# A change to a kernel

A Trainium2 kernel in raw Bass. Each change is traced through the code before it is run; then its result is given, and at the end why.

## The inputs

From the reference program:

~~~python
kernel_name = 'mk_macaron_d2_jaxref_r8_3435a4'
~~~

The reference program's inputs, by name, type and shape:

~~~text
L0_attn_x: float32 [16, 256, 128]
L0_attn_wq: float32 [128, 1024]
L0_attn_wk_down: float32 [128, 64]
L0_attn_wv_down: float32 [128, 64]
L0_attn_wk_up: float32 [32, 128]
L0_attn_wv_up: float32 [32, 128]
L0_attn_wo: float32 [1024, 128]
L0_ffn_router_w: float32 [8, 128]
L0_ffn_expert_fc: float32 [8, 128, 512]
L0_ffn_expert_proj: float32 [8, 128, 512]
L1_attn_Wq: float32 [128, 128]
L1_attn_Wk: float32 [128, 32]
L1_attn_Wv: float32 [128, 32]
L1_attn_Wo: float32 [128, 128]
L1_ffn_router_w: float32 [32, 128]
L1_ffn_router_bias: float32 [32]
L1_ffn_gate_w: float32 [32, 128, 128]
L1_ffn_up_w: float32 [32, 128, 128]
L1_ffn_down_w: float32 [32, 128, 128]
L1_ffn_sgate_w: float32 [512, 128]
L1_ffn_sup_w: float32 [512, 128]
L1_ffn_sdown_w: float32 [128, 512]
~~~

## The kernel

This version passes the check below. Parts that the changes do not touch are left out, as marked.

~~~python
import numpy as np
import concourse.bass as bass
from concourse import mybir
from contextlib import ExitStack
F32, F16, BF16, I32, U32 = (mybir.dt.float32, mybir.dt.float16, mybir.dt.bfloat16, mybir.dt.int32,
                            mybir.dt.uint32)
ALU = mybir.AluOpType
ACT = mybir.ActivationFunctionType
AX = mybir.AxisListType
P = 128
D = 128
TOKENS = 4096
NT = TOKENS // P
GT = 4
NG = NT // GT
GC = GT * P
EPS = 1e-5
SX, SW, SP = 2.0 ** 8, 2.0 ** 8, 2.0 ** 10
# ... lines 19 to 35 left out
BATCH = 16
# ... lines 37 to 39 left out
        self.sem, self.base = sem, 0
    def at(self, n):
        return self.sem, n + self.base
def stepped(eng, steps, body, unroll=4):
# ... lines 44 to 54 left out
def is_static(s):
    return isinstance(s, int)
def wait(eng, signal, n):
    if not is_static(n) or n > 0:
        eng.wait_ge(*signal.at(n))
def build(nc, a, out, phases=None):
    phases = phases or PHASES
    ctx = ExitStack()
    with ctx:
# ... lines 64 to 67 left out
        X = sb("X", [P, NT * D], F32)
        XH = sb("XH", [P, NT * 2 * D], F16)
        XT = sb("XT", [P, NG * 2 * GC], F16)
        XH4 = XH[:, :].rearrange("p (t h d) -> p t h d", h=2, d=D)
        FC = [sb(f"FC{i}", [P, L0.E * 512], F16) for i in range(2)]
        PJ = [sb(f"PJ{i}", [P, L0.E * 512], F16) for i in range(2)]
# ... lines 74 to 81 left out
        IDH = sb("IDH", [P, P], F16)
# ... lines 83 to 97 left out
        BTAB = sb("BTAB", [1, 2 * P], I32)
        DST = sb("DST", [P, NT * 4], F32)
        DSI = [sb(f"DSI{i}", [P, NT * 4], I32) for i in range(3)]
        ROW = sb("ROW", [P, NT * 4], I32)
        W4 = sb("W4", [P, NT, 4], F32)
# ... lines 103 to 106 left out
        def area(shape, dt, start=None):
            if start is not None:
                area_at[0] = start
            n = int(np.prod(shape))
            words = n if dt == F32 else -(-n // 2)
            v = AREA[:, area_at[0]:area_at[0] + words]
            area_at[0] += words
            assert area_at[0] <= AREA_WORDS
            v = v if dt == F32 else v.bitcast(dt)
            if len(shape) == 2:
                v = v.rearrange("p (a b) -> p a b", b=shape[1])
            if len(shape) == 3:
                v = v.rearrange("p (a b c) -> p a b c", b=shape[1], c=shape[2])
            return v
# ... lines 121 to 141 left out
        NM = area([2, 4], F32)
# ... lines 143 to 147 left out
        WOH = area([HEADS * D], F32)
        WLAT = [area([KV * D], F32) for _ in range(2)]
        WUPS = [area([P], F32) for _ in range(2)]
        WKV = [area([KV * D], F32) for _ in range(2)]
        AW = [area([352], F16, 0), area([352], F16)]
        AO = [area([D], F16) for _ in range(2)]
        COS, SIN = (area([2, 160], F32) for _ in range(2))
        MASKR = area([4], F32)
        LNSP = area([1], F32)
        RT = area([2, 160], F32)
# ... lines 158 to 171 stand in the diff
        OTB = area([2 * P], F16)
        WST = PF1[:, 0, 0:352 + P]
        STG = area([2, 2048], F32, 2048)
        PS = ctx.enter_context(nc.psum_tensor("PS", [P, 8, 512], F32))
        def banks(b, n=1):
            return PS[:, b:b + n, :].rearrange("p b c -> p (b c)")
        for L in (L0, L1):
            L.xs = nc.dram_tensor(f"slots_{L.tag}", [L.blocks * P, 2 * D], F16, kind="Internal").ap()
            L.ys = nc.dram_tensor(f"results_{L.tag}", [L.blocks * P, D], F32, kind="Internal").ap()
        x_loaded, bias_loaded = signal("x_loaded"), signal("bias_loaded")
# ... lines 182 to 205 left out
        for name, (hi, lo), n in (("fc", FC, 4096), ("pj", PJ, 4096), ("rw0", RW["top1"], L0.E),
# ... lines 207 to 213 left out
        def product3(psum, lhs, rhs, start=True, stop=True, **kw):
            nc.tensor.matmul(psum, lhs[0], rhs[0], start=start, stop=False, **kw)
            nc.tensor.matmul(psum, lhs[0], rhs[1], start=False, stop=False, **kw)
            return nc.tensor.matmul(psum, lhs[1], rhs[0], start=False, stop=stop, **kw)
        def setup_sync(sp):
            sp.dma_start(X[:, :].rearrange("p (t d) -> p t d", d=D),
                         a["x"].rearrange("(t p) d -> p t d", p=P)).then_inc(x_loaded.sem, 16)
            sp.dma_start(BIAS[:, :], a["bias"]).then_inc(bias_loaded.sem, 16)
            for n, (src, hi, lo, m) in enumerate(splits):
                if n >= 2:
                    sp.wait_ge(*w_lo.at(n - 1))
                sp.dma_start(STG[:, n % 2, :m], src).then_inc(staged[n % 2].sem, 16)
# ... lines 226 to 230 left out
        def setup_pool(pool):
# ... lines 232 to 244 left out
            nc.gpsimd.tensor_copy(IDH[:, :], IDF[:, :]).then_inc(consts.sem, 1)
        def setup_scalar(act):
            for n, (src, hi, lo, m) in enumerate(splits):
                act.wait_ge(*staged[n % 2].at(16 * (n // 2 + 1)))
                nc.scalar.activation(hi, STG[:, n % 2, :m], ACT.Copy, scale=SW).then_inc(w_hi.sem, 1)
        def setup_vector(dve):
            nc.vector.memset(XST[:, 0, :], 0.0).then_inc(zeros.sem, 1)
            for n, (src, hi, lo, m) in enumerate(splits):
                dve.wait_ge(*w_hi.at(n + 1))
                nc.vector.scalar_tensor_tensor(out=lo, in0=STG[:, n % 2, :m], scalar=SW, in1=hi,
                                               op0=ALU.mult, op1=ALU.subtract).then_inc(w_lo.sem, 1)
        class Chain:
            def __init__(self, eng, sig, n=0):
                self.eng, self.sig, self.n = eng, sig, n
            def __call__(self, ins):
                self.n += 1
                ins.then_inc(self.sig.sem, 1)
                self.eng.wait_ge(*self.sig.at(self.n))
        def ln_vector(dve):
            dve.wait_ge(*consts.at(CONSTS))
            with dve.Fori(0, NG) as g:
                for j in range(GT):
                    nc.vector.bn_stats(STAT[:, bass.ds(g * GT + j, 1), :].rearrange("p a b -> p (a b)"),
                                       X[:, bass.ds((g * GT + j) * D, D)]).then_inc(ln_step.sem, 1)
            dve.wait_ge(*ln_step.at(NT))
# ... lines 270 to 277 left out
            nc.vector.tensor_tensor(VAR[:, :], VAR[:, :], TMPS[:, :], ALU.add).then_inc(ln_var.sem, 1)
            dve.wait_ge(*ln_rstd.at(1))
            link(nc.vector.tensor_scalar(RSTD[:, :], RSTD[:, :], SX, None, ALU.mult))
            with dve.Fori(0, NG // 2) as i:
# ... lines 282 to 288 left out
                for u in range(2):
                    g = i * 2 + u
                    dve.wait_ge(*ln_hi.at(g + 1))
                    nc.vector.tensor_tensor(XH4[:, bass.ds(g * GT, GT), 1, :],
                                            LNT[:, u, :].rearrange("p (t d) -> p t d", d=D),
                                            XH4[:, bass.ds(g * GT, GT), 0, :], ALU.subtract).then_inc(ln_lo.sem, 1)
# ... lines 295 to 298 left out
        def ln_scalar(act):
            with act.Fori(0, NG // 2) as i:
                for u in range(2):
                    g = i * 2 + u
                    act.wait_ge(*ln_norm.at(g + 1))
                    nc.scalar.activation(XH4[:, bass.ds(g * GT, GT), 0, :],
                                         LNT[:, u, :].rearrange("p (t d) -> p t d", d=D),
                                         ACT.Copy).then_inc(ln_hi.sem, 1)
                for u in range(2):
                    act.wait_ge(*ln_tr.at(i * 2 + u + 1))
                    nc.scalar.activation(XT[:, bass.ds((i * 2 + u) * 2 * GC, 2 * GC)],
                                         banks(u).bitcast(F16), ACT.Copy).then_inc(ln_xt[u].sem, 1)
        def ln_tensor(pe):
            pe.wait_ge(*consts.at(CONSTS))
            def turn(i):
                for u in range(2):
                    pe.wait_ge(*ln_lo.at(i * 2 + u + 1))
                    wait(pe, ln_xt[u], i)
                    bank = banks(u).bitcast(F16)
                    for h in range(2):
                        for j in range(GT):
                            t = (i * 2 + u) * GT + j
                            ins = nc.tensor.transpose(bank[:, (h * GT + j) * P:(h * GT + j + 1) * P],
                                                      XH[:, bass.ds((t * 2 + h) * D, D)], IDH[:, :])
                    ins.then_inc(ln_tr.sem, 1)
# ... lines 324 to 346 left out
        def route_vector(dve, L):
            E, K, ET = L.E, L.K, L.ET
# ... lines 349 to 369 left out
            if L is L1:
                nc.vector.tensor_tensor(ex, lg, M8[:, :, 0:1].to_broadcast([P, NT, E]),
                                        ALU.subtract).then_inc(rt_shift.sem, 1)
                nc.vector.tensor_tensor(W4[:, :, :], M8[:, :, 0:4], M8[:, :, 0:1].to_broadcast([P, NT, 4]),
                                        ALU.subtract).then_inc(rt_shift.sem, 1)
# ... lines 375 to 380 left out
            else:
                link(nc.vector.tensor_tensor(SLOT[:, :ET], OH[0][:, :ET], OH[1][:, :ET], ALU.add))
                link(nc.vector.tensor_tensor(PICK[:, :ET], OH[2][:, :ET], OH[3][:, :ET], ALU.add))
                nc.vector.tensor_tensor(MH[:, :ET], SLOT[:, :ET], PICK[:, :ET], ALU.add).then_inc(rt_choice.sem, 1)
# ... lines 385 to 439 left out
        def route_scalar(act, L):
            if L is L1:
                ex = EX[:, :L.ET]
                for n, v in enumerate((ex, W4[:, :, :])):
                    act.wait_ge(*rt_shift.at(n + 1))
                    nc.scalar.activation(v, v, ACT.Exp).then_inc(rt_exp.sem, 1)
        def carry_wait():
            nc.gpsimd.tensor_tensor(SPARE[0:1, :], HALFNEG[0:1, 0:1], HALFNEG[0:1, 0:1], ALU.add)
        def dispatch_pool(pool, L):
# ... lines 449 to 451 left out
            def turn(i):
                for u in range(2):
                    g = i * 2 + u
                    wait(pool, dp_sent[u], i * (16 * GK))
                    nc.gpsimd.tensor_copy(XST[:, u, :], XH[:, bass.ds(g * GT * 2 * D, GT * 2 * D)]
                                          ).then_inc(dp_stage.sem, 1)
                    nc.gpsimd.tensor_copy(RST[:, u, :GK], ROW[:, bass.ds(g * GK, GK)]).then_inc(dp_stage.sem, 1)
                    pool.wait_ge(*dp_stage.at(g * 2 + 2))
                    carry_wait()
                    for j in range(GT):
                        for k in range(L.K):
                            nc.gpsimd.indirect_dma_start(
                                out=L.xs, out_offset=bass.IndirectOffsetOnAxis(
                                    ap=RST[:, u, j * L.K + k:j * L.K + k + 1], axis=0),
                                in_=XST[:, u, j * 2 * D:(j + 1) * 2 * D], in_offset=None
                            ).then_inc(dp_sent[u].sem, 16)
# ... lines 468 to 495 left out
        def shared_scalar(act):
            def group(g, v):
                for j in range(SC):
# ... lines 499 to 502 left out
                    nc.scalar.activation(HA[:, (j % 2) * GC:(j % 2 + 1) * GC], banks(j % 2), ACT.Silu,
                                         scale=1.0 / (SX * SW)).then_inc(sh_silu.sem, 1)
# ... lines 505 to 510 left out
        def shared_vector(dve):
            def add(g):
# ... lines 513 to 559 left out
        def blocks_tensor(pe, L):
# ... lines 561 to 603 left out
            def experts(s, u):
                r = regs[u % 2]
                src = BTAB[0:1, s * L.J:(s + 1) * L.J] if is_static(s) else BTAB[0:1, bass.ds(s * L.J, L.J)]
# ... lines 607 to 609 left out
            def step(s, u):
# ... lines 611 to 613 left out
                before = held.get("ex")
                if not is_static(s) and u == 0:
                    before = [nc.tensor.snap(x, min_val=0, max_val=L.E - 1) for x in regs[1]]
                if is_static(s) and s == L.steps - 4:
                    before = [nc.tensor.snap(x, min_val=0, max_val=L.E - 1) for x in regs[1]]
# ... lines 619 to 680 left out
        def combine_pool(pool, L):
# ... lines 682 to 684 left out
            def turn(i):
                for u in range(2):
                    g = i * 2 + u
                    wait(pool, cb_add[u], i)
                    nc.gpsimd.tensor_copy(RST[:, u, :GK], ROW[:, bass.ds(g * GK, GK)]).then_inc(cb_stage.sem, 1)
                    pool.wait_ge(*cb_stage.at(g + 1))
                    carry_wait()
                    for c in range(GK):
                        nc.gpsimd.indirect_dma_start(
                            out=YG[:, u, c * D:(c + 1) * D], out_offset=None, in_=L.ys,
                            in_offset=bass.IndirectOffsetOnAxis(ap=RST[:, u, c:c + 1], axis=0)
                        ).then_inc(cb_got[u].sem, 16)
            first_peeled(pool, NG // 2, turn)
        def combine_vector(dve, L):
            GK = GT * L.K
            with dve.Fori(0, NG // 2) as i:
                for u in range(2):
                    g = i * 2 + u
                    dve.wait_ge(*cb_got[u].at((i + 1) * (16 * GK)))
                    if L.K == 1:
                        x = X[:, bass.ds(g * GC, GC)]
                        nc.vector.scalar_tensor_tensor(out=x, in0=YG[:, u, :GC], scalar=L.YC, in1=x, op0=ALU.mult,
                                                       op1=ALU.add).then_inc(cb_add[u].sem, 1)
# ... lines 708 to 738 left out
        def attn0_sync(sp):
            for dst, name in ((WQT, "wqT"), (WOH, "woh"), (WLAT[0][0:LAT], "wkdT"), (WLAT[1][0:LAT], "wvdT"),
                              (WUPS[0][0:LAT], "wku"), (WUPS[1][0:LAT], "wvu")):
                sp.dma_start(dst, a[name]).then_inc(a_w.sem, 16)
# ... lines 743 to 748 left out
        def attn0_tensor(pe):
# ... lines 750 to 781 left out
            def scores(g, u):
# ... lines 783 to 786 left out
                for i in range(2):
                    for q in range(2):
                        at = q * P
                        nc_, first = (q + 1) * P, q * P
# ... lines 791 to 809 left out
            def values(g, u):
                s = g * 8 + u
                pe.wait_ge(*a_plo.at(s + 1))
                if not (is_static(s) and s == 0):
                    pe.wait_ge(*a_olo.at(s))
                t = g * 4 + u // 4 * 2
                for i in range(2):
                    for k in range(2):
                        x = [XH[:, bass.ds(((t + k) * 2 + n) * D, D)] for n in range(2)]
                        c = i * 3 * P + k * 2 * P
                        w = (2 - k) * P
                        ins = product3(banks(5)[:, i * 256 + k * P:i * 256 + k * P + w], x,
                                       [PTB[n][:, s_par(u), c:c + w] for n in range(2)], k == 0, k == 1)
                ins.then_inc(a_o.sem, 1)
            def project(g, u):
                s = g * 8 + u
                pe.wait_ge(*a_olo.at(s + 1))
                b = g * 2 + u // 4
                if u % 4 == 0 and not (is_static(b) and b < 2):
                    pe.wait_ge(*a_add.at(b - 1))
                for i in range(2):
                    h = u % 4 * 2 + i
                    for q in range(2):
                        ins = product3(banks(6 + u // 4)[:, q * D:(q + 1) * D],
                                       [OB[n][:, s_par(u), i * 256 + q * P:i * 256 + (q + 1) * P] for n in range(2)],
                                       [BH[n][:, h * D:(h + 1) * D] for n in range(2)],
                                       h == 0 and q == 0, h == HEADS - 1, skip_group_check=True)
                ins.then_inc(a_out.sem, 1)
# ... lines 838 to 865 left out
        def attn0_scalar(act):
# ... lines 867 to 871 left out
            for n, w in enumerate((AH, BH)):
                nc.scalar.activation(w[0][:, :], banks(3 + 2 * n, 2), ACT.Copy, scale=SW).then_inc(a_whi.sem, 1)
# ... lines 874 to 880 left out
            def exp(g, u):
                s = g * 8 + u
                act.wait_ge(*a_mx.at(s + 1))
                if not (is_static(s) and s < 2):
                    act.wait_ge(*a_tr.at(s - 1))
                for i in range(2):
                    for q in range(2):
                        o = PF[:, s_par(u), (i * 3 + q) * P:(i * 3 + 2 * q + 1) * P]
                        ins = nc.scalar.activation(o, banks(1 + i)[:, q * P:(2 * q + 1) * P], ACT.Exp,
                                                   bias=NM[:, s_par(u), i * 2 + q:i * 2 + q + 1], scale=SCALE0,
                                                   accum_out=RS[:, s_par(u), i * 2 + q:i * 2 + q + 1])
                ins.then_inc(a_ex.sem, 1)
            def phi(g, u):
                s = g * 8 + u
                act.wait_ge(*a_tr.at(s + 1))
                if not (is_static(s) and s < 2):
                    act.wait_ge(*a_o.at(s - 1))
                nc.scalar.activation(PTB[0][:, s_par(u), :].rearrange("p (i c) -> p i c", i=2),
                                     PS[:, 3:5, 0:3 * P], ACT.Copy, scale=SP).then_inc(a_phi.sem, 1)
# ... lines 900 to 918 left out
        def attn0_vector(dve):
            for n, w in enumerate((AH, BH)):
                dve.wait_ge(*a_whi.at(n + 1))
                nc.vector.scalar_tensor_tensor(out=w[1][:, :], in0=banks(3 + 2 * n, 2), scalar=SW, in1=w[0][:, :],
                                               op0=ALU.mult, op1=ALU.subtract).then_inc(a_wlo.sem, 1)
            def zlo(g, u):
                s = g * 8 + u
                dve.wait_ge(*a_zhi.at(s + 1))
                nc.vector.scalar_tensor_tensor(out=ZB[1][:, s_par(u), :], in0=banks(0), scalar=1.0 / SW,
                                               in1=ZB[0][:, s_par(u), :], op0=ALU.mult, op1=ALU.subtract
                                               ).then_inc(a_zlo.sem, 1)
            def row_max(g, u):
# ... lines 931 to 935 left out
                nc.vector.reduce_max(nm[:, :, 0], PS[:, 1:3, 0:P], axis=AX.X)
                nc.vector.reduce_max(nm[:, :, 1], PS[:, 1:3, P:3 * P], axis=AX.X).then_inc(a_step.sem, 1)
                dve.wait_ge(*a_step.at(2 * s + 1))
                nc.vector.tensor_scalar(NM[:, s_par(u), :], NM[:, s_par(u), :], -SCALE0, None, ALU.mult
                                        ).then_inc(a_mx.sem, 1)
            def norm(g, u):
                s = g * 8 + u
                dve.wait_ge(*a_ex.at(s + 1))
                nc.vector.reciprocal(RS[:, s_par(u), :], RS[:, s_par(u), :]).then_inc(a_step.sem, 1)
                dve.wait_ge(*a_step.at(2 * s + 2))
                for i in range(2):
                    for q in range(2):
                        o = PF[:, s_par(u), (i * 3 + q) * P:(i * 3 + 2 * q + 1) * P]
                        ins = nc.vector.tensor_scalar(o, o, RS[:, s_par(u), i * 2 + q:i * 2 + q + 1], None, ALU.mult)
                ins.then_inc(a_nm.sem, 1)
            def plo(g, u):
# ... lines 952 to 954 left out
                nc.vector.scalar_tensor_tensor(out=PTB[1][:, s_par(u), :].rearrange(two, i=2),
                                               in0=PS[:, 3:5, 0:3 * P], scalar=SP,
                                               in1=PTB[0][:, s_par(u), :].rearrange(two, i=2),
                                               op0=ALU.mult, op1=ALU.subtract).then_inc(a_plo.sem, 1)
            def olo(g, u):
                s = g * 8 + u
                dve.wait_ge(*a_ohi.at(s + 1))
                nc.vector.scalar_tensor_tensor(out=OB[1][:, s_par(u), :], in0=banks(5), scalar=1.0 / SP,
                                               in1=OB[0][:, s_par(u), :], op0=ALU.mult, op1=ALU.subtract
                                               ).then_inc(a_olo.sem, 1)
            def add(g, u):
                dve.wait_ge(*a_out.at(g * 8 + u + 1))
                x = X[:, bass.ds((g * 2 + u // 4) * 2 * D, 2 * D)]
                nc.vector.scalar_tensor_tensor(out=x, in0=banks(6 + u // 4)[:, 0:2 * D], scalar=1.0 / (SX * SW),
                                               in1=x, op0=ALU.mult, op1=ALU.add).then_inc(a_add.sem, 1)
            def step(g, u):
# ... lines 971 to 977 left out
                if exists(s):
                    norm(g, u)
                if exists(s - 1):
                    plo(*back(g, u, 1))
                if u % 4 == 3 and exists(s - 4):
                    add(*back(g, u, 4))
            zlo(0, 0)
            attention_steps(dve, step)
            add(AS // 8 - 1, 7)
        ATTN0_COUNTS = {a_w: 96, a_cst: 3, a_kv: 1, a_kvc: 1, a_prod: 1, a_whi: 2, a_wlo: 2, a_add: BATCH,
                        a_step: 2 * AS}
        ATTN0_COUNTS.update({s: AS for s in (a_z, a_zhi, a_zlo, a_s, a_mx, a_ex, a_nm, a_tr, a_phi, a_plo, a_o,
# ... lines 990 to 1007 stand in the diff
                sp.dma_start(dst, a[name]).then_inc(b_w.sem, 16)
        def attn1_pool(pool):
            pool.wait_ge(*ln_lo.at(NG))
            for n, (buf, v) in enumerate([(q[:, :, :], 0.0) for q in QP] + [(KP[:, :, :, :], 0.0),
                                                                            (MASKR[:, :], 1.0), (LNSP, LOGSP)]):
                nc.gpsimd.memset(buf, v).then_inc(b_cst.sem, 1)
            ones = VP[:, :, :].rearrange("p t (g c) -> p t g c", c=17)[:, :, :, 8]
            nc.gpsimd.memset(ones, 1.0).then_inc(b_cst.sem, 1)
            pool.wait_ge(*b_cst.at(8))
            nc.gpsimd.memset(KP[:, :, :, 24], MSCALE).then_inc(b_cst.sem, 1)
            nc.gpsimd.affine_select(out=MASKR[:, :], in_=MASKR[:, :], compare_op=ALU.is_ge, fill=0.0, base=0,
                                    pattern=[[-32, 4]], channel_multiplier=1).then_inc(b_cst.sem, 1)
            pool.wait_ge(*b_cst.at(10))
# ... lines 1021 to 1191 stand in the diff
                dve.wait_ge(*b_whi.at(n + 1))
# ... lines 1193 to 1259 stand in the diff
        ATTN1_COUNTS.update({s: 4 * NT for s in (b_s, b_max, b_st, b_exp, b_phi, b_plo, b_pv)})
        def moe_counts(L):
            g = NG // 2
            c = {logits: NG, rt_step: route_steps(L), rt_choice: 1, rt_pos: 1, rt_bex: 1, rt_brow: 1, rt_tab: 1,
                 rt_row: 1, dp_stage: 2 * NG, bl_tr: L.steps, bl_xt: L.steps, bl_up: L.steps, bl_act: L.steps,
                 bl_h: L.steps, bl_hi: L.steps, bl_lo: L.steps, bl_dn: L.steps, bl_y: L.steps, cb_stage: NG}
            for u in range(2):
                c.update({dp_sent[u]: 16 * GT * L.K * g, bl_st[u]: 8 * L.steps, cb_got[u]: 16 * GT * L.K * g,
                          cb_add[u]: g})
            for u in range(4):
                c[bl_load[u]] = 4 * L.steps
            if L is L1:
                c.update({rt_shift: 2, rt_exp: 2, sh_gu: NT, sh_silu: NT, sh_h: NT, sh_hi: NT, sh_lo: NT,
                          sh_y: NG, sh_add: NG, cb_step: 3 * NG})
            return c
        def counts(ph):
# ... lines 1276 to 1280 left out
            if ph == "attn1":
                c.update(ATTN1_COUNTS)
            return c
        every = [s for s in {**LN_COUNTS, **moe_counts(L0), **moe_counts(L1), **ATTN0_COUNTS,
                               **ATTN1_COUNTS}]
        def each_phase(run):
# ... lines 1287 to 1289 left out
            for ph in phases:
# ... lines 1291 to 1297 left out
                if ph == "attn1":
                    ready = [(b_oadd.sem, b_oadd.base)]
# ... lines 1300 to 1302 left out
        def _(sp):
# ... lines 1304 to 1316 left out
            sp.dma_start(out.rearrange("(t p) d -> p t d", p=P),
                         X[:, :].rearrange("p (t d) -> p t d", d=D)).then_inc(written.sem, 16)
# ... lines 1319 to 1443 left out
~~~

## The check

Each version is built for the chip and then run in the instruction-level simulator with its race detector on. The run must end, and the outputs must be finite and agree with the reference within bounds. A version can fail by a data race, a semaphore race, a deadlock, NaN or inf, wrong values, a read of memory that it has not written, or a refusal by the build. The simulator fills memory that was never written with NaN and refuses most reads of bytes that still belong to an earlier tile.

## Change 1, to the kernel above

~~~diff
--- before.py
+++ after.py
@@ -158,14 +158,13 @@
         RF = area([2, 160], F32)
         QP = [area([16, 32], F16) for _ in range(4)]
         KP = area([4, 4, 32], F16)
-        KTB = area([4, 256], F16)
-        KB = area([2, 4, 1024], F16)
+        KTB = area([2, 512], F16)
         VP = area([NT, 68], F16)
         QT1, QT2 = (area([2, 512], F16) for _ in range(2))
         MX = area([2, 16], F32)
         PF1 = area([2, 1024], F32)
         PB1 = [area([2, 1024], F16) for _ in range(2)]
-        OS = area([2, 16 * 17], F32)
+        OS = area([16 * 17], F32)
         ON = area([16, 8], F32)
         RC = area([16], F32)
         ONB = [area([P], F16) for _ in range(2)]
@@ -990,18 +989,18 @@
                                              a_ohi, a_olo, a_out)})
         MSCALE = 2.0 ** 14
         SCALE1 = float(D) ** -0.5 / (SX * SX)
-        def tile_exists(t):
-            return not is_static(t) or 0 <= t < NT
+        bank1 = banks(1).bitcast(F16)
+        KB = [w[:, :].rearrange("p (r k) -> p r k", r=4) for w in (*FC, *PJ)]
+        def tile_exists(i, c):
+            return not is_static(i) or 0 <= c < NT
         def tile_turns(eng, turn):
-            for t in range(-3, 4):
-                turn(t, t % 4)
-            with eng.Fori(1, NT // 4 - 1) as i:
-                for u in range(4):
-                    turn(i * 4 + u, u)
-            for t in range(NT - 4, NT + 1):
-                turn(t, t % 4)
-        def batch_of(t, u):
-            return t // 2 if is_static(t) else (t - u) // 2 + u // 2
+            for c in range(-4, 4):
+                turn(0, c)
+            with eng.Fori(0, (NT - 8) // 8) as i:
+                for c in range(4, 12):
+                    turn(i, c)
+            for c in range(NT - 4, NT + 2):
+                turn(0, c)
         def attn1_sync(sp):
             for dst, name in ((WST[:, 0:352], "aqkv"), (WST[:, 352:], "awo"),
                               (COS[:, :, :], "acos"), (SIN[:, :, :], "asin")):
@@ -1021,171 +1020,167 @@
             nc.gpsimd.affine_select(out=MASKR[:, :], in_=MASKR[:, :], compare_op=ALU.is_ge, fill=0.0, base=31,
                                     pattern=[[32, 4]], channel_multiplier=-1).then_inc(b_cst.sem, 1)
             pool.wait_ge(*b_cst.at(11))
-            def pack(t, u):
+            def pack(i, c):
+                t = i * 8 + c
                 wait(pool, b_rope, t + 1)
                 wait(pool, b_ktr, t)
                 wait(pool, b_q2tr, t - 3)
                 carry_wait()
-                rf = RF[:, u % 2, :]
+                rf, qp = RF[:, c % 2, :], QP[c % 4]
                 q8 = rf[:, 0:P].rearrange("p (h c) -> p h c", c=8)
-                k8 = rf[:, P:160].rearrange("p (g c) -> p g c", c=8)
-                nc.gpsimd.tensor_copy(QP[u][:, :, 0:8], q8).then_inc(b_pstep.sem, 1)
-                nc.gpsimd.tensor_copy(QP[u][:, :, 8:16], q8)
-                nc.gpsimd.memset(QP[u][:, :, 24], 0.0)
-                for r in range(4):
-                    nc.gpsimd.tensor_copy(KP[:, :, r, 0:8], k8)
-                    ins = nc.gpsimd.tensor_copy(KP[:, :, r, 16:24], k8)
-                ins.then_inc(b_pstep.sem, 1)
-                wait(pool, b_pstep, 2 * t + 2)
+                k8 = rf[:, P:160].rearrange("p (g c) -> p g c", c=8).unsqueeze(2).to_broadcast([P, 4, 4, 8])
+                nc.gpsimd.tensor_copy(qp[:, :, 0:8], q8)
+                nc.gpsimd.tensor_copy(qp[:, :, 8:16], q8)
+                nc.gpsimd.memset(qp[:, :, 24], 0.0)
+                nc.gpsimd.tensor_copy(KP[:, :, :, 0:8], k8)
+                nc.gpsimd.tensor_copy(KP[:, :, :, 16:24], k8).then_inc(b_pstep.sem, 1)
+                wait(pool, b_pstep, t + 1)
                 carry_wait()
-                nc.gpsimd.tensor_tensor(QP[u][:, :, 16:24], q8, QP[u][:, :, 0:8], ALU.subtract)
-                for r in range(4):
-                    ins = nc.gpsimd.tensor_tensor(KP[:, :, r, 8:16], k8, KP[:, :, r, 0:8], ALU.subtract)
-                ins.then_inc(b_pack.sem, 1)
-            def masks(t, u):
-                b = batch_of(t, u)
-                wait(pool, b_kt, t + 1)
-                wait(pool, b_st, 4 * t - 12)
-                carry_wait()
-                for r in range(4):
-                    ins = nc.gpsimd.tensor_scalar(KB[:, u // 2, r, :], KTB[:, :, :].rearrange("p g k -> p (g k)"),
-                                                  MASKR[:, r:r + 1], None, ALU.mult)
-                ins.then_inc(b_kb.sem, 1)
-            def turn(t, u):
-                if tile_exists(t + 3):
-                    pack(t + 3, (u + 3) % 4)
-                    if u % 2 == 0:
-                        masks(t + 3, (u + 3) % 4)
+                nc.gpsimd.tensor_tensor(qp[:, :, 16:24], q8, qp[:, :, 0:8], ALU.subtract)
+                nc.gpsimd.tensor_tensor(KP[:, :, :, 8:16], k8, KP[:, :, :, 0:8], ALU.subtract
+                                        ).then_inc(b_pack.sem, 1)
+            def turn(i, c):
+                if tile_exists(i, c + 4):
+                    pack(i, c + 4)
             tile_turns(pool, turn)
         def attn1_tensor(pe):
             pe.wait_ge(*b_wlo.at(2))
             pe.wait_ge(*b_cst.at(11))
             for u in range(2):
                 pe.wait_ge(*ln_xt[u].at(NG // 2))
-            def scores(t, u, g):
+            def scores(i, c, g):
+                t = i * 8 + c
                 wait(pe, b_q1, t + 1)
-                wait(pe, b_kb, batch_of(t, u) + 1)
+                wait(pe, b_kb, (i * 4 + c // 2) * 2 + 2)
                 wait(pe, b_max, 4 * t + g)
                 for rr in range(2):
-                    ins = nc.tensor.matmul(banks(2 + rr), QT1[:, u % 2, g * P:(g + 1) * P],
-                                           KB[:, u // 2, 2 * rr:2 * rr + 2, g * 256:(g + 1) * 256],
+                    ins = nc.tensor.matmul(banks(2 + rr), QT1[:, c % 2, g * P:(g + 1) * P],
+                                           KB[c // 2 % 4][:, 2 * rr:2 * rr + 2, g * 256:(g + 1) * 256],
                                            start=True, stop=True)
                 ins.then_inc(b_s.sem, 1)
-            def by_key(t, u, g):
+            def by_key(i, c, g):
+                t = i * 8 + c
                 wait(pe, b_q2, t + 1)
                 wait(pe, b_exp, 4 * t + g)
                 for k in range(2):
                     for r in range(4):
                         ins = nc.tensor.matmul(banks(4 + k)[:, r * P:(r + 1) * P],
-                                               KB[:, u // 2, r, g * 256 + k * P:g * 256 + (k + 1) * P],
-                                               QT2[:, u % 2, g * P:(g + 1) * P], start=True, stop=True)
+                                               KB[c // 2 % 4][:, r, g * 256 + k * P:g * 256 + (k + 1) * P],
+                                               QT2[:, c % 2, g * P:(g + 1) * P], start=True, stop=True)
                 ins.then_inc(b_st.sem, 1)
-            def values(t, u, g):
+            def values(i, c, g):
+                t = i * 8 + c
                 wait(pe, b_plo, 4 * t + g + 1)
                 if g == 0:
                     wait(pe, b_oc, t)
-                first = t - t % 2 if is_static(t) else t - u % 2
                 for r in range(4):
                     o = (4 * g + r) * 17
                     for k in range(2):
-                        v = VP[:, bass.ds(first + k, 1), g * 17:(g + 1) * 17].rearrange("p a c -> p (a c)")
+                        v = VP[:, bass.ds(i * 8 + c // 2 * 2 + k, 1), g * 17:(g + 1) * 17].rearrange("p a c -> p (a c)")
                         p = [PB1[n][:, g % 2, (k * 4 + r) * P:(k * 4 + r + 1) * P] for n in range(2)]
                         nc.tensor.matmul(banks(6)[:, o:o + 17], p[0], v, start=k == 0, stop=False)
                         ins = nc.tensor.matmul(banks(6)[:, o:o + 9], p[1], v[:, 0:9], start=False, stop=k == 1)
                 ins.then_inc(b_pv.sem, 1)
-            def project(t, u):
+            def project(i, c):
+                t = i * 8 + c
                 wait(pe, b_vlo, t)
-                g4 = (t // 4) if is_static(t) else (t - u) // 4
-                x = [XT[:, bass.ds(g4 * 2 * GC + n * GC + u * P, P)] for n in range(2)]
+                x = [XT[:, bass.ds((i * 2 + c // 4) * 2 * GC + n * GC + c % 4 * P, P)] for n in range(2)]
                 product3(banks(0)[:, 0:352], x, [AW[n][:, :] for n in range(2)]).then_inc(b_proj.sem, 1)
-            def four(dst, src, sig):
+            def four(src, sig):
                 for g in range(4):
-                    ins = nc.tensor.transpose(dst[:, g * P:(g + 1) * P], src(g), IDH[:, :])
+                    ins = nc.tensor.transpose(bank1[:, g * P:(g + 1) * P], src(g), IDH[:, :])
                 ins.then_inc(sig.sem, 1)
-            bank1 = banks(1).bitcast(F16)
-            def turn(t, u):
+            def q_four(c, sig):
+                four(lambda g: QP[c % 4][:, 4 * g:4 * g + 4, :].rearrange("p r c -> p (r c)"), sig)
+            def turn(i, c):
+                t = i * 8 + c
+                if tile_exists(i, c + 4):
+                    project(i, c + 4)
+                if tile_exists(i, c + 3):
+                    wait(pe, b_pack, t + 4)
+                    wait(pe, b_q1, t + 3)
+                    four(lambda g: KP[:, g, :, :].rearrange("p r c -> p (r c)"), b_ktr)
                 for g in range(4):
-                    if tile_exists(t + 1):
-                        scores(t + 1, (u + 1) % 4, g)
-                    if tile_exists(t):
-                        by_key(t, u, g)
-                        if g > 0:
-                            values(t, u, g - 1)
-                if tile_exists(t):
-                    values(t, u, 3)
-                if tile_exists(t + 3):
-                    project(t + 3, (u + 3) % 4)
-                    wait(pe, b_pack, t + 4)
-                    wait(pe, b_q1, t + 2)
-                    four(bank1, lambda g: KP[:, g, :, :].rearrange("p r c -> p (r c)"), b_ktr)
-                if tile_exists(t + 1):
-                    wait(pe, b_m, t + 2)
-                    if tile_exists(t + 3):
-                        wait(pe, b_kt, t + 4)
-                    else:
-                        wait(pe, b_q1, t + 2)
-                    four(bank1, lambda g: QP[(u + 1) % 4][:, 4 * g:4 * g + 4, :].rearrange("p r c -> p (r c)"),
-                         b_q2tr)
-                if tile_exists(t + 2):
-                    if tile_exists(t + 1):
-                        wait(pe, b_q2, t + 2)
-                    else:
-                        wait(pe, b_kt, t + 4)
-                    four(bank1, lambda g: QP[(u + 2) % 4][:, 4 * g:4 * g + 4, :].rearrange("p r c -> p (r c)"),
-                         b_q1tr)
-                if tile_exists(t - 1):
-                    wait(pe, b_olo, t)
-                    wait(pe, b_oadd, t - 1)
-                    for n in range(2):
-                        ins = nc.tensor.transpose(banks(7).bitcast(F16)[:, n * P:(n + 1) * P], ONB[n][:, :],
-                                                  IDH[:, :])
-                    ins.then_inc(b_otr.sem, 1)
-                    wait(pe, b_ot, t)
-                    product3(banks(7)[:, 0:D], [OTB[:, n * P:(n + 1) * P] for n in range(2)],
-                             [AO[n][:, :] for n in range(2)]).then_inc(b_y.sem, 1)
+                    if tile_exists(i, c):
+                        by_key(i, c, g)
+                    if tile_exists(i, c + 2):
+                        scores(i, c + 2, g)
+                    before = c - 1 if g < 2 else c
+                    if tile_exists(i, before):
+                        values(i, before, (g - 2) % 4)
+                    if g == 0 and tile_exists(i, c + 1):
+                        wait(pe, b_m, t + 2)
+                        if tile_exists(i, c + 3):
+                            wait(pe, b_kt, t + 4)
+                        else:
+                            wait(pe, b_q1, t + 3 if tile_exists(i, c + 2) else NT)
+                            wait(pe, b_q2, t + 1)
+                        q_four(c + 1, b_q2tr)
+                    if g == 0 and tile_exists(i, c - 2):
+                        wait(pe, b_olo, t - 1)
+                        wait(pe, b_oadd, t - 2)
+                        for n in range(2):
+                            ins = nc.tensor.transpose(banks(7).bitcast(F16)[:, n * P:(n + 1) * P], ONB[n][:, :],
+                                                      IDH[:, :])
+                        ins.then_inc(b_otr.sem, 1)
+                    if g == 1 and tile_exists(i, c + 3):
+                        if tile_exists(i, c + 1):
+                            wait(pe, b_q2, t + 2)
+                        else:
+                            wait(pe, b_kt, t + 4)
+                        q_four(c + 3, b_q1tr)
+                    if g == 2 and tile_exists(i, c - 2):
+                        wait(pe, b_ot, t - 1)
+                        product3(banks(7)[:, 0:D], [OTB[:, n * P:(n + 1) * P] for n in range(2)],
+                                 [AO[n][:, :] for n in range(2)]).then_inc(b_y.sem, 1)
             tile_turns(pe, turn)
         def attn1_scalar(act):
             act.wait_ge(*b_w.at(64))
             for n, (w, c, m) in enumerate(((AW, 0, 352), (AO, 352, P))):
                 nc.scalar.activation(w[0][:, :], WST[:, c:c + m], ACT.Copy, scale=SW).then_inc(b_whi.sem, 1)
             act.wait_ge(*b_cst.at(11))
-            def turn(t, u):
-                if tile_exists(t):
-                    for g in range(4):
-                        n = 4 * t + g
-                        wait(act, b_st, n + 1)
-                        wait(act, b_plo, n - 1)
-                        nc.scalar.activation(PF1[:, g % 2, :], banks(4, 2), ACT.Exp, bias=LNSP[:, 0:1],
-                                             scale=SCALE1).then_inc(b_exp.sem, 1)
-                        wait(act, b_exp, n + 1)
-                        wait(act, b_pv, n - 1)
-                        nc.scalar.activation(PB1[0][:, g % 2, :], PF1[:, g % 2, :], ACT.Copy
-                                             ).then_inc(b_phi.sem, 1)
-                    wait(act, b_pv, 4 * t + 4)
-                    wait(act, b_olo, t - 1)
-                    nc.scalar.activation(OS[:, u % 2, :], banks(6)[:, 0:272], ACT.Copy).then_inc(b_oc.sem, 1)
-                if tile_exists(t + 3):
-                    wait(act, b_proj, t + 4)
-                    v = VP[:, bass.ds(t + 3, 1), :].rearrange("p t (g c) -> p (t g) c", c=17)
+            def exp(i, c, g):
+                n = 4 * (i * 8 + c) + g
+                wait(act, b_st, n + 1)
+                wait(act, b_plo, n - 1)
+                nc.scalar.activation(PF1[:, g % 2, :], banks(4, 2), ACT.Exp, bias=LNSP[:, 0:1],
+                                     scale=SCALE1).then_inc(b_exp.sem, 1)
+            def phi(i, c, g):
+                n = 4 * (i * 8 + c) + g
+                wait(act, b_exp, n + 1)
+                wait(act, b_pv, n - 1)
+                nc.scalar.activation(PB1[0][:, g % 2, :], PF1[:, g % 2, :], ACT.Copy).then_inc(b_phi.sem, 1)
+            def turn(i, c):
+                t = i * 8 + c
+                if tile_exists(i, c + 4):
+                    wait(act, b_proj, t + 5)
+                    v = VP[:, bass.ds(t + 4, 1), :].rearrange("p t (g c) -> p (t g) c", c=17)
                     nc.scalar.activation(v[:, :, 0:8], banks(0)[:, 320:352].rearrange("p (g c) -> p g c", c=8),
                                          ACT.Copy, scale=1.0 / SW).then_inc(b_vhi.sem, 1)
-                if tile_exists(t - 1):
-                    wait(act, b_on, t)
-                    nc.scalar.activation(ONB[0][:, :], ON[:, :, :].rearrange("p h c -> p (h c)"), ACT.Copy
-                                         ).then_inc(b_ohi.sem, 1)
-                if tile_exists(t + 3):
+                if tile_exists(i, c + 3):
                     wait(act, b_ktr, t + 4)
-                    if u % 2 == 1:
-                        wait(act, b_kb, batch_of(t + 3, (u + 3) % 4))
-                    k = (u + 3) % 2
-                    nc.scalar.activation(KTB[:, :, k * P:(k + 1) * P],
-                                         banks(1).bitcast(F16)[:, 0:512].rearrange("p (g k) -> p g k", g=4),
-                                         ACT.Copy).then_inc(b_kt.sem, 1)
-                if tile_exists(t + 2):
-                    wait(act, b_q1tr, t + 3)
-                    wait(act, b_s, 4 * t + 4)
-                    nc.scalar.activation(QT1[:, u % 2, :], banks(1).bitcast(F16)[:, 0:512], ACT.Copy
-                                         ).then_inc(b_q1.sem, 1)
+                    wait(act, b_kb, t + 2)
+                    nc.scalar.activation(KTB[:, (c + 3) % 2, :], bank1[:, 0:512], ACT.Copy).then_inc(b_kt.sem, 1)
+                for g in range(4):
+                    if tile_exists(i, c):
+                        exp(i, c, g)
+                    before = c - 1 if g < 1 else c
+                    if tile_exists(i, before):
+                        phi(i, before, (g - 1) % 4)
+                    if g == 1 and tile_exists(i, c - 1):
+                        wait(act, b_pv, 4 * t)
+                        wait(act, b_on, t - 1)
+                        nc.scalar.activation(OS[:, :], banks(6)[:, 0:272], ACT.Copy).then_inc(b_oc.sem, 1)
+                    if g == 2 and tile_exists(i, c + 3):
+                        wait(act, b_q1tr, t + 4)
+                        wait(act, b_s, 4 * t + 8)
+                        nc.scalar.activation(QT1[:, (c + 3) % 2, :], bank1[:, 0:512], ACT.Copy
+                                             ).then_inc(b_q1.sem, 1)
+                    if g == 3 and tile_exists(i, c - 1):
+                        wait(act, b_on, t)
+                        wait(act, b_otr, t - 1)
+                        nc.scalar.activation(ONB[0][:, :], ON[:, :, :].rearrange("p h c -> p (h c)"), ACT.Copy
+                                             ).then_inc(b_ohi.sem, 1)
             tile_turns(act, turn)
         def attn1_vector(dve):
             for n, (w, c, m) in enumerate(((AW, 0, 352), (AO, 352, P))):
@@ -1193,67 +1188,86 @@
                 nc.vector.scalar_tensor_tensor(out=w[1][:, :], in0=WST[:, c:c + m], scalar=SW, in1=w[0][:, :],
                                                op0=ALU.mult, op1=ALU.subtract).then_inc(b_wlo.sem, 1)
             dve.wait_ge(*b_cst.at(11))
-            def turn(t, u):
+            def rope(i, c):
+                t = i * 8 + c
+                wait(dve, b_vhi, t + 1)
+                wait(dve, b_pack, t - 1)
+                wait(dve, b_rope, t)
+                nc.vector.scalar_tensor_tensor(out=RT[:, 0, :], in0=banks(0)[:, 0:160], scalar=1.0 / SW,
+                                               in1=COS[:, c % 2, :], op0=ALU.mult, op1=ALU.mult)
+                nc.vector.scalar_tensor_tensor(out=RT[:, 1, :], in0=banks(0)[:, 160:320], scalar=1.0 / SW,
+                                               in1=SIN[:, c % 2, :], op0=ALU.mult, op1=ALU.mult
+                                               ).then_inc(b_rstep.sem, 1)
+                vp = VP[:, bass.ds(t, 1), :].rearrange("p t (g c) -> p (t g) c", c=17)
+                nc.vector.scalar_tensor_tensor(out=vp[:, :, 9:17],
+                                               in0=banks(0)[:, 320:352].rearrange("p (g c) -> p g c", c=8),
+                                               scalar=1.0 / SW, in1=vp[:, :, 0:8], op0=ALU.mult,
+                                               op1=ALU.subtract).then_inc(b_vlo.sem, 1)
+                wait(dve, b_rstep, t + 1)
+                nc.vector.tensor_tensor(RF[:, c % 2, :], RT[:, 0, :], RT[:, 1, :], ALU.add).then_inc(b_rope.sem, 1)
+            def masks(i, c):
+                wait(dve, b_kt, i * 8 + c + 1)
+                wait(dve, b_st, 4 * (2 * (i * 4 + c // 2) - 5))
+                kb = KB[c // 2 % 4].rearrange("p r (g k) -> p r g k", g=4)
+                for r in range(4):
+                    ins = nc.vector.tensor_scalar(kb[:, r, :, c % 2 * P:(c % 2 + 1) * P],
+                                                  KTB[:, c % 2, :].rearrange("p (g k) -> p g k", g=4),
+                                                  MASKR[:, r:r + 1], None, ALU.mult)
+                ins.then_inc(b_kb.sem, 1)
+            def norm(i, c):
+                t = i * 8 + c
+                wait(dve, b_oc, t + 1)
+                os = OS[:, :].rearrange("p (h c) -> p h c", c=17)
+                nc.vector.tensor_tensor(ON[:, :, :], os[:, :, 0:8], os[:, :, 9:17], ALU.add)
+                nc.vector.reciprocal(RC[:, :], os[:, :, 8]).then_inc(b_nstep.sem, 1)
+                wait(dve, b_nstep, t + 1)
+                nc.vector.tensor_tensor(ON[:, :, :], ON[:, :, :], RC[:, :].unsqueeze(2).to_broadcast([P, 16, 8]),
+                                        ALU.mult).then_inc(b_on.sem, 1)
+            def turn(i, c):
+                t = i * 8 + c
+                if tile_exists(i, c + 1):
+                    wait(dve, b_max, 4 * t + 8)
+                    wait(dve, b_q1tr, t + 2)
+                    nc.vector.tensor_scalar(QP[(c + 1) % 4][:, :, 24], MX[:, (c + 1) % 2, :], -1.0 / MSCALE, None,
+                                            ALU.mult).then_inc(b_m.sem, 1)
                 for g in range(4):
-                    if tile_exists(t + 1):
-                        n = 4 * (t + 1) + g
-                        wait(dve, b_s, n + 1)
-                        nc.vector.reduce_max(MX[:, (u + 1) % 2, 4 * g:4 * g + 4],
+                    if tile_exists(i, c + 2):
+                        wait(dve, b_s, 4 * t + g + 9)
+                        nc.vector.reduce_max(MX[:, c % 2, 4 * g:4 * g + 4],
                                              PS[:, 2:4, :].rearrange("p b (r k) -> p (b r) k", k=256), axis=AX.X
                                              ).then_inc(b_max.sem, 1)
-                    if tile_exists(t):
-                        wait(dve, b_phi, 4 * t + g + 1)
-                        nc.vector.tensor_tensor(PB1[1][:, g % 2, :], PF1[:, g % 2, :], PB1[0][:, g % 2, :],
+                    before = c - 1 if g < 1 else c
+                    if tile_exists(i, before):
+                        wait(dve, b_phi, 4 * t + g)
+                        v = (g - 1) % 2
+                        nc.vector.tensor_tensor(PB1[1][:, v, :], PF1[:, v, :], PB1[0][:, v, :],
                                                 ALU.subtract).then_inc(b_plo.sem, 1)
-                if tile_exists(t + 1):
-                    wait(dve, b_max, 4 * t + 8)
-                    wait(dve, b_q1tr, t + 2)
-                    nc.vector.tensor_scalar(QP[(u + 1) % 4][:, :, 24], MX[:, (u + 1) % 2, :], -1.0 / MSCALE, None,
-                                            ALU.mult).then_inc(b_m.sem, 1)
-                if tile_exists(t - 1):
-                    wait(dve, b_oc, t)
-                    wait(dve, b_olo, t - 1)
-                    os = OS[:, (u - 1) % 2, :].rearrange("p (h c) -> p h c", c=17)
-                    nc.vector.tensor_tensor(ON[:, :, :], os[:, :, 0:8], os[:, :, 9:17], ALU.add)
-                    nc.vector.reciprocal(RC[:, :], os[:, :, 8]).then_inc(b_nstep.sem, 1)
-                    wait(dve, b_nstep, t)
-                    nc.vector.tensor_tensor(ON[:, :, :], ON[:, :, :],
-                                            RC[:, :].unsqueeze(2).to_broadcast([P, 16, 8]), ALU.mult
-                                            ).then_inc(b_on.sem, 1)
-                if tile_exists(t + 3):
-                    v = (u + 3) % 2
-                    wait(dve, b_vhi, t + 4)
-                    wait(dve, b_pack, t + 2)
-                    nc.vector.scalar_tensor_tensor(out=RT[:, 0, :], in0=banks(0)[:, 0:160], scalar=1.0 / SW,
-                                                   in1=COS[:, v, :], op0=ALU.mult, op1=ALU.mult)
-                    nc.vector.scalar_tensor_tensor(out=RT[:, 1, :], in0=banks(0)[:, 160:320], scalar=1.0 / SW,
-                                                   in1=SIN[:, v, :], op0=ALU.mult, op1=ALU.mult
-                                                   ).then_inc(b_rstep.sem, 1)
-                    wait(dve, b_rstep, t + 4)
-                    nc.vector.tensor_tensor(RF[:, v, :], RT[:, 0, :], RT[:, 1, :], ALU.add).then_inc(b_rope.sem, 1)
-                    vp = VP[:, bass.ds(t + 3, 1), :].rearrange("p t (g c) -> p (t g) c", c=17)
-                    nc.vector.scalar_tensor_tensor(out=vp[:, :, 9:17],
-                                                   in0=banks(0)[:, 320:352].rearrange("p (g c) -> p g c", c=8),
-                                                   scalar=1.0 / SW, in1=vp[:, :, 0:8], op0=ALU.mult,
-                                                   op1=ALU.subtract).then_inc(b_vlo.sem, 1)
-                if tile_exists(t - 1):
+                    if g == 0 and tile_exists(i, c + 4):
+                        rope(i, c + 4)
+                    if g == 0 and tile_exists(i, c + 1):
+                        wait(dve, b_q2tr, t + 2)
+                        wait(dve, b_st, 4 * t)
+                        nc.vector.tensor_copy(QT2[:, (c + 1) % 2, :], bank1[:, 0:512]).then_inc(b_q2.sem, 1)
+                    if g == 1 and tile_exists(i, c + 3):
+                        masks(i, c + 3)
+                    if g == 1 and tile_exists(i, c - 2):
+                        wait(dve, b_otr, t - 1)
+                        wait(dve, b_y, t - 2)
+                        nc.vector.tensor_copy(OTB[:, :], banks(7).bitcast(F16)[:, 0:2 * P]).then_inc(b_ot.sem, 1)
+                    if g == 2 and tile_exists(i, c - 1):
+                        norm(i, c - 1)
+                    if g == 3 and tile_exists(i, c - 2):
+                        wait(dve, b_y, t - 1)
+                        x = X[:, bass.ds((t - 2) * D, D)]
+                        nc.vector.scalar_tensor_tensor(out=x, in0=banks(7)[:, 0:D], scalar=1.0 / (SX * SW), in1=x,
+                                                       op0=ALU.mult, op1=ALU.add).then_inc(b_oadd.sem, 1)
+                if tile_exists(i, c - 1):
                     wait(dve, b_ohi, t)
+                    wait(dve, b_otr, t - 1)
                     nc.vector.tensor_tensor(ONB[1][:, :], ON[:, :, :].rearrange("p h c -> p (h c)"), ONB[0][:, :],
                                             ALU.subtract).then_inc(b_olo.sem, 1)
-                if tile_exists(t + 1):
-                    wait(dve, b_q2tr, t + 2)
-                    wait(dve, b_st, 4 * t)
-                    nc.vector.tensor_copy(QT2[:, (u + 1) % 2, :], banks(1).bitcast(F16)[:, 0:512]
-                                          ).then_inc(b_q2.sem, 1)
-                if tile_exists(t - 1):
-                    wait(dve, b_otr, t)
-                    nc.vector.tensor_copy(OTB[:, :], banks(7).bitcast(F16)[:, 0:2 * P]).then_inc(b_ot.sem, 1)
-                    wait(dve, b_y, t)
-                    x = X[:, bass.ds((t - 1) * D, D)]
-                    nc.vector.scalar_tensor_tensor(out=x, in0=banks(7)[:, 0:D], scalar=1.0 / (SX * SW), in1=x,
-                                                   op0=ALU.mult, op1=ALU.add).then_inc(b_oadd.sem, 1)
             tile_turns(dve, turn)
-        ATTN1_COUNTS = {b_w: 64, b_cst: 11, b_whi: 2, b_wlo: 2, b_kb: BATCH, b_pstep: 2 * NT}
+        ATTN1_COUNTS = {b_w: 64, b_cst: 11, b_whi: 2, b_wlo: 2, b_kb: NT, b_pstep: NT}
         ATTN1_COUNTS.update({s: NT for s in (b_proj, b_rope, b_vhi, b_vlo, b_pack, b_ktr, b_kt, b_q1tr, b_q1, b_m,
                                              b_q2tr, b_q2, b_oc, b_on, b_ohi, b_olo, b_otr, b_ot, b_y, b_oadd,
                                              b_nstep, b_rstep)})
~~~

### Trace

1. The diff, hunk by hunk.
- Areas: `KTB` becomes `[2, 512]` (per tile parity), the area `KB` goes, and `OS` becomes a single `[16 * 17]`.
- Schedule: `KB` is now four views of `FC[0]`, `FC[1]`, `PJ[0]`, `PJ[1]`. `tile_turns` passes `(i, c)`, and `batch_of` goes.
- Pool: `pack` runs four tiles ahead with one `b_pstep` per tile. `masks` leaves Pool.
- Tensor: `scores` runs two tiles ahead (was one) and waits on a per-tile `b_kb`. Projection runs four ahead, key transpose three, `q1tr` three, `q2tr` one, and `values` lags two groups. Output work is for `c - 2`. Banks 0 to 7 are used.
- Scalar: `exp`/`phi` are staggered, with copies to `KTB`, `QT1`, `OS`, `ONB[0]`.
- Vector: `rope`, `masks`, `norm` are placed inside the g loop. `masks` increments `b_kb` once per tile.
- Counts: `b_kb: NT`, `b_pstep: NT`.

2. Turns and indices. The prologue runs c = -4..3 with i = 0. The loop has (32 - 8) // 8 = 3 trips, c = 4..11, so t = 4..27. The tail is c = 28..33. `c + 4` reaches 2*8 + 11 + 4 = 31 in the last trip and `c - 2` starts at 2, so "always exists" inside the loop is correct. Tile index modulo 2, 4 and 8 is kept because each trip adds 8. `project` called with c + 4 = 8 reads group i*2 + 2, which is tile 8. These indices agree.

3. Is the new `KB` shape right? The splits give 4096 columns for `FC` and `PJ`, so `"p (r k) -> p r k", r=4` gives k = 1024 = 4 groups * 256. `masks` writes `kb[:, r, :, c % 2 * P:(c % 2 + 1) * P]`, 4 * 128 elements, and its source is `KTB[:, c % 2, :]` as 4 by 128. The shapes match, and both operands are SBUF on Vector. Whether the weights in `FC`/`PJ` are needed after this phase lies in omitted lines.

4. Are the Pool operands legal? `k8` becomes `[P, 4, 4, 8]` with a broadcast third dimension, and the output `KP[:, :, :, 0:8]` has the same shape, all in SBUF. Cross-instruction reads of `qp` and `KP` in the subtracts follow `wait(pool, b_pstep, t + 1)`, and the last of five Pool instructions carries the increment. Pool cores serve their own 16 partitions, and all five work partition by partition, so no core reads another's output.

5. Turn c = -4 (t = -4). PE: `project(0)` fills bank 0, `b_proj` = 1. Scalar copies V, `b_vhi` = 1. Vector, g = 0: `rope(0)` waits `b_vhi` 1, then sets `b_rstep` 1, `b_vlo` 1, `b_rope` 1. Pool: `pack(0)` waits `b_rope` 1 and ends with `b_pack` = 1. Bank 0 has Scalar reading first, then Vector, then PE behind `b_vlo`, so these do not collide.

6. Turn c = -3. PE: `project(1)` after `b_vlo` 1. The key transpose of tile 0 waits `b_pack` 1 and gives `b_ktr` = 1. At g = 1, `tile_exists(i, c + 1)` is false, so `wait(pe, b_kt, t + 4)` is `b_kt` >= 1. Then `q1tr(0)` runs, `b_q1tr` = 1. Scalar: V of tile 1, `KTB[:, 0, :]` (`b_kt` = 1), and at g = 2 `QT1[:, 0, :]`, `b_q1` = 1. Vector: g = 0 has `rope(1)`, whose `wait(dve, b_rope, t)` protects `RT`. g = 1 has `masks(0)`, so `b_kb` = 1. Bank 1 goes from the key transpose to Scalar's copy to `q1tr` behind `b_kt`, and is ordered.

7. Turn c = -2, PE side. `project(2)` waits `b_vlo` 2, met. The key transpose of tile 1 waits `b_pack` 2 and `b_q1` 1, both met, and `b_ktr` = 2. Then g = 0: tile -2 does not exist, but `tile_exists(i, c + 2)` is tile 0, so `scores(0, 0, 0)` runs. Its waits are `b_q1` >= 1 (met), and `wait(pe, b_kb, (i * 4 + c // 2) * 2 + 2)` with its own c = 0, hence `b_kb` >= 2. `b_max` >= 0 is skipped. Who brings `b_kb` from 1 to 2?

8. The only incrementer of `b_kb` is the last line of `masks`. Its only call is `if g == 1 and tile_exists(i, c + 3): masks(i, c + 3)` on Vector. Tile 1 is masked in turn c = -2, at g = 1.

9. What precedes that on Vector in turn -2? Tile -1 does not exist, so the `b_m` block is skipped. At g = 0, `tile_exists(i, c + 2)` is tile 0, so the first wait is `wait(dve, b_s, 4 * t + g + 9)` = -8 + 0 + 9 = 1. `b_s` is incremented only by `scores`, and the first increment is `scores(0, 0, 0)`. Vector therefore stops before `masks(1)`, while PE stops before the scores that would release it.

10. Does any other engine break the cycle? Scalar in turn -2 copies V of tile 2 and `KTB[:, 1, :]` (`b_ktr` 2 met, `b_kt` = 2), then at g = 2 waits `b_q1tr` 2. That transpose belongs to PE's g = 1, behind the stuck scores. Pool wants `b_rope` 3 for `pack(2)`, and `rope(2)` stands after the stuck reduction on Vector. Nobody else touches `b_s` or `b_kb`.

11. Could `wait` drop one of the two? It skips only static n <= 0, and here the values are 2 and 1. `at` adds the same base to a signal for waits, so a base cannot satisfy them early; the phase counts `b_kb: NT` (32 calls) and `b_s: 4 * NT` match the full numbers of increments. Vector's and PE's streams are in order, so `masks(1)` cannot overtake the waiting reduction. The removed code did not have this shape: scores ran at `t + 1` while the masks ran at `t + 3` on Pool, a separate engine.

12. Does it recur? At even t, scores(t + 2, 0) needs `b_kb` t + 4, supplied by `masks(t + 3)` in the same turn at g = 1 after `wait(dve, b_s, 4t + 9)`. The same cycle is written into every even turn; the first is met at t = -2.

13. Remaining places, briefly. `OS` is rewritten by Scalar behind `b_on` t - 1, which `norm`'s last read precedes. `ONB[0]` is rewritten behind `b_otr` t - 1. `KB` reuse waits `b_st` 4 * (2 * pair - 5). For pair 4 that is 12, covering by_key of tiles 0 to 2 while pair 0 holds only tiles 0 and 1, so it closes.

14. Weighing. The circle between `scores(0, 0, 0)` and the Vector reduction is fixed by two in-order streams and does not depend on timing. Nothing traced before it races or reads unwritten bytes. The forecast is that the attn1 phase stalls in its third prologue turn, with PE on `b_kb` 2 and Vector on `b_s` 1.

Verdict before the run: it deadlocks (chance of passing: 3 in 100).

### Result

The version deadlocked.

~~~text
DeadlockException: Deadlock detected!
simulate(): machine quiescent with 12 timeline(s) still parked — deadlock:
  Core 0: DVE waits for PE, PE waits for DVE.
  The program has branches, so an instruction said to be still to come may never run.
  Core 0: DVE is stuck at I-8037 (TensorReduce, kernel.py:1236): attn1_scores_by_query (Sem189) is 0 and must be >= 1. PE I-20484 (Matmult, kernel.py:1057) would add 1, but comes 1 instruction after I-20483, where PE is stuck; 63 more instructions would add to it.
  Core 0: PE is stuck at I-20483 (Matmult, kernel.py:1057): attn1_keys_masked (Sem165) is 1 and must be >= 2. DVE I-8052 (TensorScalarPtr, kernel.py:1213) would add 1, but comes 10 instructions after I-8037, where DVE is stuck; 14 more instructions would add to it.
  Core 0: SP is stuck at I-469 (EventSemaphore, just before kernel.py:542): route_steps (Sem121) is 99 and must be >= 142. DVE I-9426 (TensorScalarPtr, kernel.py:357) would add 1, but comes 618 instructions after I-8037, wher
~~~

## Trying a fix

Steps 7 to 9 found it: DVE I-8037 is `reduce_max` waiting for b_s 1, PE I-20483 is `scores` waiting for b_kb 2. A repair must run `masks(i, c + 3)` before that turn's first reduction; moving this one call keeps the new schedule.

~~~diff
--- before.py
+++ after.py
@@ -1231,4 +1231,6 @@
                     nc.vector.tensor_scalar(QP[(c + 1) % 4][:, :, 24], MX[:, (c + 1) % 2, :], -1.0 / MSCALE, None,
                                             ALU.mult).then_inc(b_m.sem, 1)
+                if tile_exists(i, c + 3):
+                    masks(i, c + 3)
                 for g in range(4):
                     if tile_exists(i, c + 2):
@@ -1249,6 +1251,4 @@
                         wait(dve, b_st, 4 * t)
                         nc.vector.tensor_copy(QT2[:, (c + 1) % 2, :], bank1[:, 0:512]).then_inc(b_q2.sem, 1)
-                    if g == 1 and tile_exists(i, c + 3):
-                        masks(i, c + 3)
                     if g == 1 and tile_exists(i, c - 2):
                         wait(dve, b_otr, t - 1)
~~~

The moved masks wait for `b_kt` t + 4, which PE and Scalar supply at the start of the same turn from work of earlier turns, and for `b_st` counts already reached, so the circle opens. Counts and space stay the same. Followed through prologue, loop and tail, the other waits close. The main risk is what the deadlock hid, above all a later use of the `FC` and `PJ` contents in lines left out. Success is likely. Chance of passing: 84 in 100.

The patched version passed the check.

The run confirms that the moved call opens the circle and that its waits close; the patched version was not run on a chip. The patch cures the fault. It gives up one overlap: the first `reduce_max` of an odd turn now stands behind that turn's `KTB` copy and the masks too. The call could also stand inside the loop at g = 0, ahead of `reduce_max`. The "must" in the try is too strong: it holds for even turns while `scores` stays two tiles ahead and `masks` three. Masking a tile a turn earlier, or running `scores` one tile ahead as before, could open the circle too. Use of `FC` and `PJ` in left-out lines passed in the simulator.

## Why change 1 failed

The deciding rule is the code's own wait values and program order. A wait can never end when its increment stands behind another wait for a result that the waiter gives only after the first wait. Before the change the masks stood on Pool's queue with `pack`, and `scores` ran at `t + 1` while the masks ran at `t + 3`.

The Trainium skill's PSUM page states that Vector's queue is strict FIFO and that TensorE matmuls start in program order, so a chip would hang too (not run).

The trace in hindsight. The forecast was right, and steps 7 to 9 decided it. Step 12 is false in "written into every even turn": the cycle needs tiles t + 2 and t + 3 to exist, so it stands in even turns -2 to 28 and is absent from -4, 30 and 32. Step 3 left the later need for the `FC` and `PJ` weights to omitted lines; the patched version keeps that reuse and passes, which settles it for the simulator only. The buffer reuse in step 13 lay behind the stall; the patched version runs through it and passes.

To carry over. When a producer is moved onto the queue of a consumer's consumer, or a consumer is run further ahead, write out each queue's order for the first turn where both exist, then for the loop and the tail. Check that the increment a wait needs does not stand behind a wait for something that the waiter gives only later; a wait for what it has already given is harmless.
